# A change to a kernel

A Trainium2 kernel in raw Bass. Each change is traced through the code before it is run; then its result is given, and at the end why.

## The inputs

From the reference program:

~~~python
kernel_name = 'mk_adaln_d2_jaxref_r8_4b4669'
~~~

The reference program's inputs, by name, type and shape:

~~~text
L0_attn_x: float32 [16, 256, 128]
L0_attn_w_q: float32 [128, 1024]
L0_attn_w_kv: float32 [128, 1024]
L0_attn_w_o: float32 [1024, 128]
L0_attn_k_weights: float32 [1, 16, 1, 64]
L0_ffn_norm_weight: float32 [128]
L0_ffn_router_w: float32 [8, 128]
L0_ffn_router_b: float32 [8]
L0_ffn_fc1_w: float32 [8, 512, 128]
L0_ffn_fc1_b: float32 [8, 512]
L0_ffn_fc2_w: float32 [8, 128, 512]
L0_ffn_fc2_b: float32 [8, 128]
L0_c: float32 [16, 128]
L0_wmod: float32 [128, 768]
L1_attn_Wq: float32 [8, 16, 128, 64]
L1_attn_bq: float32 [8, 16, 64]
L1_attn_Wk: float32 [8, 16, 128, 64]
L1_attn_bk: float32 [8, 16, 64]
L1_attn_Wv: float32 [8, 16, 128, 64]
L1_attn_bv: float32 [8, 16, 64]
L1_attn_Wo: float32 [8, 1024, 128]
L1_attn_bo: float32 [8, 128]
L1_attn_ln1_s: float32 [8, 128]
L1_attn_ln1_b: float32 [8, 128]
L1_attn_W1: float32 [8, 128, 512]
L1_attn_b1: float32 [8, 512]
L1_attn_W2: float32 [8, 512, 128]
L1_attn_b2: float32 [8, 128]
L1_attn_ln2_s: float32 [8, 128]
L1_attn_ln2_b: float32 [8, 128]
L1_ffn_Wg: float32 [128, 8]
L1_ffn_We: float32 [8, 128, 128]
L1_ffn_be: float32 [8, 128]
L1_c: float32 [16, 128]
L1_wmod: float32 [128, 768]
~~~

## The kernel

This version passes the check below. Parts that the changes do not touch are left out, as marked.

~~~python
from contextlib import ExitStack
import numpy as np
import concourse.bass as bass
from concourse import mybir
F32 = mybir.dt.float32
F32R = mybir.dt.float32r
BF16 = mybir.dt.bfloat16
I32 = mybir.dt.int32
U32 = mybir.dt.uint32
ALU = mybir.AluOpType
ACT = mybir.ActivationFunctionType
AX = mybir.AxisListType
P = 128
BATCH, SEQ, D = 16, 256, 128
TOKENS = BATCH * SEQ
TILES = TOKENS // P
HEADS, VAL = 16, 64
CH = HEADS * VAL
NC = CH // P
LAYERS = 8
FF = 512
NF = FF // P
EXPERTS = 8
CAP = TOKENS // EXPERTS
MASKED = -1.0e6
MOD_EPS = 1e-5
SA, CA, GA, SB, CB, GB = range(6)
# ... lines 28 to 133 left out
def causal_attention_phase(nc, sem, d, g):
    with ExitStack() as ctx:
        sb = lambda n, s, t=F32: ctx.enter_context(nc.sbuf_tensor(n, s, t))
        ps = lambda n, s: ctx.enter_context(nc.psum_tensor(n, s, F32))
# ... lines 138 to 163 left out
        turn = [ps(f"a_turn{i}", [P, 512]) for i in range(2)]
# ... lines 165 to 192 left out
        def _(act):
# ... lines 194 to 196 left out
            def modulate(b):
                act.wait_ge(c["h_filled"], b + 2)
                act.activation(h[:], misc[:, 0:SEQ], ACT.Identity, bias=g["mod"][:, 0, SA, bass.ds(b, 1)],
                               scale=g["mod"][:, 0, CA, bass.ds(b, 1)]).then_inc(c["h_ready"], 1)
            def drain_q(b, j):
                act.wait_ge(c["q_filled"], 4 * b + j + 2)
                for k in range(2):
                    last = act.activation(q_t[:, 2 * j + k, :], bank[j][:, k * SEQ:(k + 1) * SEQ], ACT.Copy,
                                          scale=g["kw"][:, 2 * j + k:2 * j + k + 1])
# ... lines 206 to 213 left out
            def heads(b, last_turn):
                for p in range(PAIRS + 1):
                    if p < PAIRS:
# ... lines 217 to 220 left out
                        for k in range(2):
                            act.activation(probs[:, s, k, 0:P], pair[s][:, k, 0:P], ACT.Exp,
                                           bias=negmax[:, p, k:k + 1])
# ... lines 224 to 254 left out
        def _(dve):
# ... lines 256 to 266 left out
            def normalise(b):
                dve.wait_ge(c["rstd_ready"], b + 2)
                for i in range(QT):
                    dve.tensor_scalar(xn[:, i, :], g["x"][:, bass.ds(b * QT + i, 1), :], moments[:, i, 0:1], rstd[:, i, :],
                                      ALU.subtract, ALU.mult).then_inc(c["xn_ready"], 1)
# ... lines 272 to 477 left out
def router_phase(nc, sem, d, g):
    with ExitStack() as ctx:
        sb = lambda n, s, t=F32: ctx.enter_context(nc.sbuf_tensor(n, s, t))
        ps = lambda n, s: ctx.enter_context(nc.psum_tensor(n, s, F32))
# ... lines 482 to 500 left out
        w_in, b_in, w_ready, bn_done, stats_ready, var_ready, rstd_ready = (
# ... lines 502 to 530 left out
        def _(act):
            def modulate(n, s):
                act.wait_ge(c["x_turned"], n + 2)
                for k in range(2):
                    cols = slice(k * SEQ, (k + 1) * SEQ)
                    act.activation(h_t[:, s, cols], turned_x[s][:, cols], ACT.Identity, bias=g["mod"][:, 0, SB, bass.ds(2 * n + k, 1)],
                                   scale=g["mod"][:, 0, CB, bass.ds(2 * n + k, 1)]).then_inc(c["h_ready"], 1)
            def turn(n, s, more):
                if more:
                    act.wait_ge(c["logits_filled"], n + 1)
                    modulate(n + 1, 1 - s)
                act.wait_ge(c["h_turned"], n + 2)
                act.wait_ge(c["ms_ready"], n + 1)
                act.wait_ge(c["squared"], GT * n + 1)
                for i in range(GT):
                    act.activation(square[:, i, :], turned_h[s][:, i, :], ACT.Square, scale=float(D) ** -0.5,
                                   accum_out=mean_sq[:, i, :]).then_inc(c["squared"], 1)
# ... lines 548 to 550 left out
        def _(dve):
# ... lines 552 to 554 left out
            def normalise(n, s):
                for i in range(GT):
                    dve.tensor_scalar(xn[:, s, i, :], g["x"][:, bass.ds(n * GT + i, 1), :], moments[:, bass.ds(n * GT + i, 1), 0:1],
                                      rstd[:, bass.ds(n * GT + i, 1)], ALU.subtract, ALU.mult).then_inc(c["xn_ready"], 1)
            def turn(n, s, more):
# ... lines 560 to 576 left out
        def _(pe):
# ... lines 578 to 582 left out
            def turn(n, s, more):
# ... lines 584 to 598 left out
def select_phase(nc, sem, d, g):
    with ExitStack() as ctx:
        sb = lambda n, s, t=F32: ctx.enter_context(nc.sbuf_tensor(n, s, t))
        ps = lambda n, s: ctx.enter_context(nc.psum_tensor(n, s, F32))
        ET = [P, EXPERTS, TILES]
        QB = CAP // P
        VALS = 5
# ... lines 606 to 610 left out
        before = sb("s_before", [P, P], BF16)
# ... lines 612 to 632 left out
        values = sb("s_values", [P, EXPERTS * TILES, QB, VALS], BF16)
# ... lines 634 to 645 left out
        step, prefixed, hot_ready, slotted, split_step = (sem("s_" + n) for n in "step prefixed hot_ready slotted split_step".split())
# ... lines 647 to 802 left out
def experts_phase(nc, sem, d, g):
    with ExitStack() as ctx:
        sb = lambda n, s, t=F32: ctx.enter_context(nc.sbuf_tensor(n, s, t))
        ps = lambda n, s: ctx.enter_context(nc.psum_tensor(n, s, F32))
        QB = CAP // P
        zeros = sb("e_zeros", [P, 8, D])
        bias = sb("e_bias", [LAYERS, 2 * CH])
# ... lines 810 to 814 left out
        w2 = sb("e_w2", [P, EXPERTS, NF, D])
# ... lines 816 to 822 left out
        hid = sb("e_hid", [P, 2, NF, CAP])
# ... lines 824 to 959 left out
def combine_phase(nc, sem, d, g):
    with ExitStack() as ctx:
# ... lines 962 to 981 left out
        def _(act):
            for b in range(BATCH):
                act.activation(diag[:, b, :], g["ident"][:], ACT.Copy, scale=g["mod"][:, 0, GB, b:b + 1]).then_inc(diag_ready, 1)
        @block.vector
        def _(dve):
            for q in range(QX):
                dve.wait_ge(loaded[q], 16)
                dve.wait_ge(gate_filled, q + 1)
                for t in range(8 * q, 8 * q + 8):
                    dve.scalar_tensor_tensor(term[:, t, :], total[:, t, :], g["inv_gates"][:, t:t + 1],
                                             gate[q][:, (t // 2) % 4, :], ALU.mult, ALU.mult).then_inc(term_ready, 1)
# ... lines 993 to 1002 left out
def stack_entry_phase(nc, sem, d, g):
    with ExitStack() as ctx:
        sb = lambda n, s, t=F32: ctx.enter_context(nc.sbuf_tensor(n, s, t))
        ps = lambda n, s: ctx.enter_context(nc.psum_tensor(n, s, F32))
# ... lines 1007 to 1014 left out
        xn_ready, x_turned, state_t_ready = (sem("n_" + n) for n in "xn_ready x_turned state_t_ready".split())
# ... lines 1016 to 1022 left out
        def _(act):
            for n in range(TURNS):
                act.wait_ge(x_turned, n + 1)
                for k in range(2):
                    cols = slice(k * SEQ, (k + 1) * SEQ)
                    last = act.activation(g["state_t"][:, n, cols], turned_x[n % 2][:, cols], ACT.Identity,
                                          bias=g["mod"][:, 1, SA, 2 * n + k:2 * n + k + 1],
                                          scale=g["mod"][:, 1, CA, 2 * n + k:2 * n + k + 1])
                last.then_inc(state_t_ready, 1)
            act.wait_ge(state_t_ready, TURNS)
        @block.vector
        def _(dve):
            tile_moments(dve, g["x"], stats, moments, bn_done, stats_ready)
            for n in range(TURNS):
# ... lines 1037 to 1039 left out
                for i in range(GT):
                    t = n * GT + i
                    dve.tensor_scalar(xn[:, n % 2, i, :], g["x"][:, t, :], moments[:, t, 0:1], rstd[:, t:t + 1],
                                      ALU.subtract, ALU.mult).then_inc(xn_ready, 1)
        @block.tensor
        def _(pe):
            for n in range(TURNS):
                pe.wait_ge(xn_ready, GT * n + GT)
                if n >= 2:
                    pe.wait_ge(state_t_ready, n - 1)
# ... lines 1050 to 1052 left out
def stack_phase(nc, sem, d, g):
    UNIT = 4 * P
    UNITS = LAYERS * (TOKENS // UNIT)
    PER = TOKENS // UNIT
    LN_EPS, Z_EPS, LEAST_SUM = 1e-6, 1e-6, 1e-30
    with ExitStack() as ctx:
        sb = lambda n, s, t=F32: ctx.enter_context(nc.sbuf_tensor(n, s, t))
        ps = lambda n, s: ctx.enter_context(nc.psum_tensor(n, s, F32))
# ... lines 1061 to 1063 left out
        raw_2 = sb("t_raw_2", [P, NF, D])
# ... lines 1065 to 1070 left out
        w2 = sb("t_w2", [P, NF, D])
# ... lines 1072 to 1082 left out
        sum_k = sb("t_sum_k", [P, 2, 2, NC])
        sum_kv = sb("t_sum_kv", [P, 2, 2, NC])
        z_scale = sb("t_z_scale", [P, 2, 2, NC])
# ... lines 1086 to 1092 left out
        y1 = sb("t_y1", [P, UNIT])
        x1 = sb("t_x1", [P, 2, UNIT])
        x1_hi = sb("t_x1_hi", [P, UNIT], F32R)
        x1_lo = sb("t_x1_lo", [P, UNIT], F32R)
        hid = sb("t_hid", [P, NF, UNIT])
        y2 = sb("t_y2", [P, UNIT])
# ... lines 1099 to 1108 left out
        m0 = ps("t_m0", [P, UNIT])
        m1 = ps("t_m1", [P, UNIT])
        names = ("k_filled k_exp k_ready q_filled q_exp q_less_one q_ready v_filled v_drained kv_step scale_ready kv_ready "
                 "ln_ready recip_ready att_ready o_filled y1_ready z1_ready z1_turned bn1_done stats1_ready var1_ready rstd1_ready "
                 "n1_ready n1_turned x1_ready x1_hi_ready x1_split w1_filled hid_ready w2_filled y2_ready z2_ready z2_turned "
                 "bn2_done stats2_ready var2_ready rstd2_ready n2_ready n2_turned state_t_ready x_hi_ready x_split "
                 "w_hi_ready w_ready b3_ready wo_ready w1_hi_ready w1_ready w2_ready "
                 "raw_w_in raw_b_in raw_o_in raw_1_in raw_2_in").split()
        c = {n: sem("t_" + n) for n in names}
        zeroed, const_in, free_seen = sem("t_zeroed"), sem("t_const_in"), sem("t_free_seen")
        block = ctx.enter_context(nc.Block())
        layer_of = lambda u: u >> 3
        place_of = lambda u: u & 7
        KV_STEPS = 4
        def run(eng, step):
            for t in range(4):
# ... lines 1125 to 1131 stand in the diff
            return 0 <= at - lag < UNITS
        def layer_in_range(u):
            layer = layer_of(u)
            if not isinstance(layer, int):
                layer = nc.s_assert_within(layer, 0, LAYERS - 1, skip_runtime_bounds_check_because="units end at 63")
            return layer
        @block.sync
        def _(sp):
            start_counters(sp, c.values())
            sp.sem_inc(c["state_t_ready"], PER)
# ... lines 1142 to 1144 left out
            with sp.Fori(0, LAYERS) as n:
                once, thrice = sp.snap(n + 1), sp.snap(3 * n + 1)
                sp.wait_ge(c["w_ready"], thrice)
                sp.sem_inc(free_seen, 1)
                sp.dma_start(raw_w[:, 0, :], d["wk"][bass.ds(n, 1), :, :].rearrange("a p c -> (a p) c")).then_inc(c["raw_w_in"], 16)
                sp.dma_start(raw_w[:, 1, :], d["wq"][bass.ds(n, 1), :, :].rearrange("a p c -> (a p) c")).then_inc(c["raw_w_in"], 16)
                sp.dma_start(raw_w[:, 2, :], d["wv"][bass.ds(n, 1), :, :].rearrange("a p c -> (a p) c")).then_inc(c["raw_w_in"], 16)
                sp.wait_ge(c["b3_ready"], once)
                sp.sem_inc(free_seen, 1)
                for kind in range(2):
                    for half in range(2):
                        row = 32 * (2 * kind + half)
                        sp.dma_start(raw_b[row:row + 3, :, :],
                                     g["bias_dram"][bass.ds(n, 1), :, kind * CH:(kind + 1) * CH]
# ... lines 1159 to 1161 left out
                sp.dma_start(raw_o[:], d["wo"][bass.ds(n, 1), :, :, :].rearrange("a p k c -> (a p) k c")).then_inc(c["raw_o_in"], 16)
                sp.wait_ge(c["w1_ready"], once)
                sp.sem_inc(free_seen, 1)
                sp.dma_start(raw_1[:], d["w1"][bass.ds(n, 1), :, :].rearrange("a p c -> (a p) c")).then_inc(c["raw_1_in"], 16)
                sp.wait_ge(c["w2_ready"], once)
                sp.sem_inc(free_seen, 1)
                sp.dma_start(raw_2[:], d["w2"][bass.ds(n, 1), :, :, :].rearrange("a p k c -> (a p) k c")).then_inc(c["raw_2_in"], 16)
        @block.tensor
        def _(pe):
            pe.wait_ge(zeroed, 6)
            ident = g["ident"][:]
            def biases(t, q):
                pe.wait_ge(c["k_ready"], 4 * t + q + 1)
                pe.wait_ge(c["q_ready"], 4 * t + q + 1)
                for kind, out in ((0, k_ps), (1, q_ps)):
                    for half in range(2):
                        rows = slice(32 * (2 * kind + half), 32 * (2 * kind + half) + 3)
                        pe.matmul(out[:, half * UNIT:(half + 1) * UNIT], b3[rows, q, :], ones_b[rows, :],
                                  start=True, stop=False, skip_group_check=True)
# ... lines 1181 to 1185 left out
            def keys(t, s, q):
                for half in range(2):
                    last = three_pass(k_ps[:, half * UNIT:(half + 1) * UNIT], 0, 2 * q + half, s, False)
                last.then_inc(c["k_filled"], 1)
            def queries(t, s, q):
                for half in range(2):
                    last = three_pass(q_ps[:, half * UNIT:(half + 1) * UNIT], 1, 2 * q + half, s, False)
                last.then_inc(c["q_filled"], 1)
            def values(t, s, q, half):
                pe.wait_ge(c["v_drained"], 8 * t + 2 * q + half + 1)
                three_pass(v_ps[:], 2, 2 * q + half, s, True).then_inc(c["v_filled"], 1)
            def project(u, s, q):
                pe.wait_ge(c["att_ready"], 4 * u + q + 2)
                if q == 0:
                    pe.wait_ge(c["y1_ready"], u + 1)
                    pe.wait_ge(c["wo_ready"], layer_of(u) + 2)
                for chunk in (2 * q, 2 * q + 1):
# ... lines 1203 to 1299 stand in the diff
            act.wait_ge(const_in, 32)
            def param(u, k):
# ... lines 1302 to 1308 stand in the diff
            def exp_keys(t, q):
                act.wait_ge(c["k_filled"], 4 * t + q + 2)
                act.activation(exp_k[:], k_ps[:], ACT.Exp, bias=-1.0).then_inc(c["k_exp"], 1)
            def exp_queries(t, q):
                act.wait_ge(c["q_filled"], 4 * t + q + 2)
                act.activation(exp_q[:], q_ps[:], ACT.Exp, bias=-1.0).then_inc(c["q_exp"], 1)
            def log_z(u, s, q):
                if q == 0:
                    act.wait_ge(c["scale_ready"], u + 2)
                act.wait_ge(c["att_ready"], 4 * u + q)
                for k in range(2):
                    for n in range(2):
                        chunk, cols = 2 * q + k, slice(n * SEQ, (n + 1) * SEQ)
                        last = act.activation(recip[:, q % 2, k * UNIT + n * SEQ:k * UNIT + (n + 1) * SEQ],
                                              feat_q[:, s, chunk, cols], ACT.Ln, bias=1.0,
                                              scale=z_scale[:, s, n, chunk:chunk + 1])
                last.then_inc(c["ln_ready"], 1)
# ... lines 1326 to 1382 stand in the diff
                    exp_queries(t, 3)
# ... lines 1384 to 1397 stand in the diff
            dve.wait_ge(const_in, 32)
            dve.wait_ge(zeroed, 6)
            def swap_bias(layer):
                dve.wait_ge(c["raw_b_in"], 64 * layer + 65)
                dve.tensor_copy(b3[:], raw_b[:]).then_inc(c["b3_ready"], 1)
            def swap(layer, k):
                dve.wait_ge(c["w_hi_ready"], 3 * layer + k + 2)
                dve.tensor_tensor(w_lo[:, k, :], raw_w[:, k, :], w_hi[:, k, :].bitcast(F32), ALU.subtract).then_inc(c["w_ready"], 1)
            def feature_k(t, s, q):
                dve.wait_ge(c["k_exp"], 4 * t + q + 2)
                if not isinstance(t, int) or 4 * t + q >= 1:
                    dve.wait_ge(c["v_drained"], 8 * t + 2 * q - 1)
                for k in range(2):
                    for n in range(2):
                        cols = slice(k * UNIT + n * SEQ, k * UNIT + (n + 1) * SEQ)
                        last = dve.scalar_tensor_tensor(feat_k[:, q % 2, cols], exp_k[:, cols], 1.0, k_ps[:, cols], ALU.min, ALU.max,
                                                        accum_out=sum_k[:, s, n, 2 * q + k:2 * q + k + 1])
                last.then_inc(c["k_ready"], 1)
            def values(t, s, q, k):
                if k == 0:
                    dve.wait_ge(c["k_ready"], 4 * t + q + 2)
                dve.wait_ge(c["v_filled"], 8 * t + 2 * q + k + 2)
                for n in range(2):
                    last = dve.tensor_tensor_reduce(junk[:, n, :], v_ps[:, n * SEQ:(n + 1) * SEQ],
# ... lines 1422 to 1432 stand in the diff
                dve.tensor_tensor(kv_all[:], sum_kv[:, s, :, :], kv_bias[:], ALU.add).then_inc(c["kv_step"], 1)
                dve.reciprocal(inv_sum[:], least[:]).then_inc(c["kv_step"], 1)
                dve.wait_ge(c["kv_step"], KV_STEPS * u + 5)
                dve.scalar_tensor_tensor(neg_mean[:, s, :, :], kv_all[:], -1.0, inv_sum[:], ALU.mult, ALU.mult).then_inc(c["kv_ready"], 1)
            def feature_q(t, s, q):
                dve.wait_ge(c["q_exp"], 4 * t + q + 2)
                dve.tensor_scalar(exp_q[:], exp_q[:], 1.0, -1.0, ALU.min, ALU.add).then_inc(c["q_less_one"], 1)
                dve.wait_ge(c["q_less_one"], 4 * t + q + 2)
                dve.scalar_tensor_tensor(feat_q[:, s, 2 * q:2 * q + 2, :], exp_q[:].rearrange("p (k t) -> p k t", k=2), 1.0,
                                         q_ps[:].rearrange("p (k t) -> p k t", k=2), ALU.add, ALU.max).then_inc(c["q_ready"], 1)
            def attention(u, s, q):
                if q == 0:
                    dve.wait_ge(c["kv_ready"], u + 2)
                dve.wait_ge(c["recip_ready"], 4 * u + q + 2)
                for k in range(2):
                    for n in range(2):
                        chunk, cols = 2 * q + k, slice(n * SEQ, (n + 1) * SEQ)
                        last = dve.tensor_scalar(feat_q[:, s, chunk, cols], recip[:, q % 2, k * UNIT + n * SEQ:k * UNIT + (n + 1) * SEQ],
                                                 -1.0, neg_mean[:, s, n, chunk:chunk + 1], ALU.add, ALU.mult)
                last.then_inc(c["att_ready"], 1)
            def layernorm_stats(u, j, bank, turned, bn_done, stats_ready):
                dve.wait_ge(turned, u + 2)
                for i in range(4):
                    dve.bn_stats(stats[:, j, i, :], bank[:, i * P:(i + 1) * P]).then_inc(bn_done, 1)
                dve.wait_ge(bn_done, 4 * u + 5)
                dve.memset(carrier[:, j:j + 1], 0.0)
                for i in range(4):
                    dve.bn_aggr(moments[:, j, i, :], stats[:, j, i, :]).then_inc(stats_ready, 1)
            def normalise(u, j, bank, out, rstd_ready, ready):
                dve.wait_ge(rstd_ready, u + 2)
# ... lines 1463 to 1535 stand in the diff
            pool.memset(ones_b[:], 1.0).then_inc(zeroed, 1)
            pool.memset(b3[:], 0.0).then_inc(zeroed, 1)
            pool.memset(raw_b[:], 0.0).then_inc(zeroed, 1)
            pool.memset(ln_eps[:], LN_EPS).then_inc(zeroed, 1)
            pool.memset(carrier[:], 0.0).then_inc(zeroed, 1)
            pool.memset(pool_carrier[:], 0.0).then_inc(zeroed, 1)
# ... lines 1542 to 1544 left out
            def copy(out, in_):
                return pool.tensor_scalar(out, in_, 1.0, 0.0, ALU.mult, ALU.add)
            def swap_wo(layer):
                pool.wait_ge(c["raw_o_in"], 16 * layer + 17)
                carry(0)
                copy(wo[:], raw_o[:]).then_inc(c["wo_ready"], 1)
            def swap_w1(layer):
                pool.wait_ge(c["raw_1_in"], 16 * layer + 17)
                carry(1)
                copy(w1_hi[:], raw_1[:]).then_inc(c["w1_hi_ready"], 1)
                pool.wait_ge(c["w1_hi_ready"], layer + 2)
                pool.tensor_tensor(w1_lo[:], raw_1[:], w1_hi[:].bitcast(F32), ALU.subtract).then_inc(c["w1_ready"], 1)
            def swap_w2(layer):
                pool.wait_ge(c["raw_2_in"], 16 * layer + 17)
                carry(2)
                copy(w2[:], raw_2[:]).then_inc(c["w2_ready"], 1)
            def rstd_of(u, j, stats_ready, var_ready, rstd_ready):
                pool.wait_ge(stats_ready, 4 * u + 5)
                pool.tensor_tensor(var_eps[:, j, :, :], moments[:, j, :, 1:2], ln_eps[:].unsqueeze(2), ALU.add).then_inc(var_ready, 1)
                pool.wait_ge(var_ready, u + 2)
                pool.tensor_tensor(rstd[:, j, :, :], var_eps[:, j, :, :], g["neghalf"][:, 0:4].unsqueeze(2), ALU.pow).then_inc(rstd_ready, 1)
            def split_x(t, s):
# ... lines 1567 to 1585 stand in the diff
            for t in range(4):
                step(t, t)
            with pool.Fori(0, LAYERS - 1) as layer:
# ... lines 1589 to 1603 stand in the diff
def stack_exit_phase(nc, sem, d, g):
    with ExitStack() as ctx:
        GT = 4
        TURNS = TILES // GT
        gated = ctx.enter_context(nc.sbuf_tensor("x_gated", [P, 2, GT * P], F32))
        turned = [ctx.enter_context(nc.psum_tensor(f"x_turned{i}", [P, GT, D], F32)) for i in range(2)]
# ... lines 1610 to 1612 left out
        def _(act):
            for n in range(TURNS):
                if n >= 2:
                    act.wait_ge(turned_back, n - 1)
                for k in range(2):
                    last = act.activation(gated[:, n % 2, k * SEQ:(k + 1) * SEQ], g["state_t"][:, n, k * SEQ:(k + 1) * SEQ],
                                          ACT.Copy, scale=g["mod"][:, 1, GA, 2 * n + k:2 * n + k + 1])
# ... lines 1620 to 1636 left out
def top2_phase(nc, sem, d, g):
    with ExitStack() as ctx:
        sb = lambda n, s, t=F32: ctx.enter_context(nc.sbuf_tensor(n, s, t))
        ps = lambda n, s: ctx.enter_context(nc.psum_tensor(n, s, F32))
# ... lines 1641 to 1674 left out
        bias = sb("m_bias", [P, 2, GT, D])
# ... lines 1676 to 1690 left out
        def _(sp):
            start_counters(sp, c.values())
# ... lines 1693 to 1700 left out
        def _(pool):
# ... lines 1702 to 1706 left out
            with pool.Fori(0, TURNS // 2) as m:
                for s in range(2):
                    n = 2 * m + s
                    x = g["x"][:, bass.ds(n * GT, GT), :]
                    for k in range(2):
# ... lines 1712 to 1716 left out
                        pool.tensor_tensor(part, part, bias[:, s, 2 * k:2 * k + 2, :], ALU.add).then_inc(c["added"], 1)
                        pool.wait_ge(c["added"], 2 * (2 * n + k) + 3)
                        pool.tensor_tensor(part, part,
                                           gate_row[:, bass.ds(2 * n + k, 1), :].broadcast_to([P, 2, D]), ALU.mult).then_inc(c["gated"], 1)
# ... lines 1721 to 1724 left out
        def _(act):
            act.wait_ge(w_in, 32)
            act.activation(w_hi[:], w_raw[:], ACT.Copy).then_inc(w_hi_ready, 1)
            for b in range(BATCH):
                act.activation(diag[:, b, :], g["ident"][:], ACT.Copy, scale=g["mod"][:, 1, GB, b:b + 1]).then_inc(diag_ready, 1)
# ... lines 1730 to 1732 left out
            def modulate(n, s):
                act.wait_ge(c["h_filled"], n + 2)
                for k in range(2):
                    cols = slice(k * SEQ, (k + 1) * SEQ)
                    act.activation(h[:, cols], h_ps[:, cols], ACT.Identity, bias=g["mod"][:, 1, SB, bass.ds(2 * n + k, 1)],
                                   scale=g["mod"][:, 1, CB, bass.ds(2 * n + k, 1)]).then_inc(c["h_ready"], 1)
                act.wait_ge(c["h_ready"], 2 * n + 3)
                act.activation(h_hi[:, s, :], h[:], ACT.Copy).then_inc(c["h_hi_ready"], 1)
            def turn(n, s, more):
                act.wait_ge(c["shifted"], n + 2)
                act.activation(exps[:], rest[:], ACT.Exp).then_inc(c["exp_ready"], 1)
                if more:
                    modulate(n + 1, 1 - s)
                act.wait_ge(c["weights_turned"], n + 2)
                act.activation(weights_t[:], wt_ps[:], ACT.Copy).then_inc(c["weights_t_ready"], 1)
                act.wait_ge(c["bias_filled"], n + 2)
                act.wait_ge(c["x_added"], n + 1)
                act.activation(bias[:, s, :, :], bias_ps[:], ACT.Copy).then_inc(c["bias_ready"], 1)
            modulate(0, 0)
            paired_turns(act, TURNS, turn)
        @block.vector
        def _(dve):
            tile_moments(dve, g["x"], stats, moments, bn_done, stats_ready)
            dve.wait_ge(w_hi_ready, 1)
            dve.tensor_tensor(w_lo[:], w_raw[:], w_hi[:].bitcast(F32), ALU.subtract).then_inc(w_split, 1)
            def normalise(n):
                for i in range(GT):
                    dve.tensor_scalar(xn[:, i, :], g["x"][:, bass.ds(n * GT + i, 1), :], moments[:, bass.ds(n * GT + i, 1), 0:1],
                                      rstd[:, bass.ds(n * GT + i, 1)], ALU.subtract, ALU.mult).then_inc(c["xn_ready"], 1)
# ... lines 1762 to 1819 left out
            def turn(n, s, more):
                gates(n)
                if more:
                    normalise(n + 1)
                mix(n, s, 0)
                mix(n, s, 1)
                if more:
                    split_h(n + 1, 1 - s)
                mix(n, s, 2)
                mix(n, s, 3)
# ... lines 1830 to 1836 left out
        def _(pe):
# ... lines 1838 to 1857 left out
            def turn(n, s, more):
# ... lines 1859 to 1981 left out
~~~

## The check

Each version is built for the chip and then run in the instruction-level simulator with its race detector on. The run must end, and the outputs must be finite and agree with the reference within bounds. A version can fail by a data race, a semaphore race, a deadlock, NaN or inf, wrong values, a read of memory that it has not written, or a refusal by the build. The simulator fills memory that was never written with NaN and refuses most reads of bytes that still belong to an earlier tile. The race detector takes semaphore waits and drains, with what follows from them, as order. Queue order serves between TensorE's matmuls and transposes, except in the row-tile case below; on another engine it does not order a compute instruction's write after an earlier compute instruction's read, whatever the distance. It also counts as data races, when nothing orders them, two engines on one PSUM bank and 32-partition quadrant, reads included; two matmuls from different row tiles of one tiling mode into one bank and quadrant; and two Pool instructions in which different Q7 cores both read or both write the same 16 partitions, the cores being counted from each operand's start partition. A wait on an engine's compute instruction covers its earlier compute instructions. Most reads of SBUF or PSUM bytes last written under another tensor's name are refused, padding included.

## Change 1, to the kernel above

~~~diff
--- before.py
+++ after.py
@@ -1125,7 +1125,7 @@
                 step(t, t)
             with eng.Fori(0, LAYERS - 1) as layer:
                 for i in range(4, 12):
-                    step(layer * PER + i, 4 + i, closing=layer + 1 if i == 7 else None)
+                    step(layer * PER + i, 4 + i, closing=layer + 1 if i == 7 else None, opening=layer + 1 if i == 8 else None)
             for t in range(UNITS - 4, UNITS + 4):
                 step(t, t)
         def active(at, lag):
@@ -1203,97 +1203,99 @@
                     last = pe.matmul(o_ps[:], wo[:, chunk, :], feat_q[:, s, chunk, :], start=(chunk == 0), stop=(chunk == NC - 1),
                                      skip_group_check=True)
                 last.then_inc(c["o_filled"], 1)
-            def first_feed_forward(t, j):
+            def first_feed_forward(u, j):
                 bank, cols = (m1, m0)[j % 2], slice(j * P, (j + 1) * P)
                 if j == 0:
-                    pe.wait_ge(c["x1_split"], t - 3 + 2)
-                    pe.wait_ge(c["w1_ready"], layer_of(t - 3) + 2)
+                    pe.wait_ge(c["x1_split"], u + 2)
+                    pe.wait_ge(c["w1_ready"], layer_of(u) + 2)
                 else:
-                    pe.wait_ge(c["hid_ready"], 4 * (t - 3) + max(j, 1))
+                    pe.wait_ge(c["hid_ready"], 4 * u + max(j, 1))
                 pe.matmul(bank[:], w1_hi[:, cols], x1_hi[:], start=True, stop=False)
                 pe.matmul(bank[:], w1_hi[:, cols], x1_lo[:], start=False, stop=False)
                 pe.matmul(bank[:], w1_lo[:, cols], x1_hi[:], start=False, stop=True).then_inc(c["w1_filled"], 1)
+            def second_feed_forward(u, follows):
+                pe.wait_ge(c["hid_ready"], 4 * u + 5)
+                pe.wait_ge(c["w2_ready"], layer_of(u) + 2)
+                if follows:
+                    pe.wait_ge(c["state_t_ready"], u - 1 + 2 + PER)
+                for j in range(NF):
+                    last = pe.matmul(m0[:], w2[:, j, :], hid[:, j, :], start=(j == 0), stop=(j == NF - 1))
+                last.then_inc(c["w2_filled"], 1)
             def turn(bank, y, turned):
                 for i in range(4):
                     last = pe.transpose(bank[:, i * P:(i + 1) * P], y[:, i * P:(i + 1) * P], ident)
                 last.then_inc(turned, 1)
-            def step(t, at, closing=None):
-                s = at % 2
+            def step(t, at, closing=None, opening=None):
+                s, r = at % 2, 1 - at % 2
                 A, B, C, Dn, E = (active(at, k) for k in range(5))
+                if C:
+                    project(t - 2, s, 1)
+                if Dn:
+                    pe.wait_ge(c["n1_ready"], 4 * (t - 3) + 5)
+                    turn(m1, y1, c["n1_turned"])
                 if A:
-                    pe.wait_ge(c["x_split"], t + 2)
-                    pe.wait_ge(c["w_ready"], 3 * layer_of(t) + 2)
                     pe.wait_ge(c["b3_ready"], layer_of(t) + 2)
                     biases(t, 0)
-                    keys(t, s, 0)
+                    pe.wait_ge(c["x_split"], t + 2)
                     pe.wait_ge(c["w_ready"], 3 * layer_of(t) + 3)
                     queries(t, s, 0)
-                if E:
-                    pe.wait_ge(c["hid_ready"], 4 * (t - 4) + 5)
-                    pe.wait_ge(c["w2_ready"], layer_of(t - 4) + 2)
-                    if active(at, 5):
-                        pe.wait_ge(c["state_t_ready"], t - 5 + 2 + PER)
-                    for j in range(NF):
-                        last = pe.matmul(m0[:], w2[:, j, :], hid[:, j, :], start=(j == 0), stop=(j == NF - 1))
-                    last.then_inc(c["w2_filled"], 1)
+                    keys(t, s, 0)
+                if B:
+                    values(t - 1, r, 3, 0)
+                if Dn:
+                    first_feed_forward(t - 3, 0)
+                if C:
+                    project(t - 2, s, 2)
+                    project(t - 2, s, 3)
+                if B:
+                    values(t - 1, r, 3, 1)
+                if Dn:
+                    if E:
+                        pe.wait_ge(c["y2_ready"], t - 4 + 2)
+                    first_feed_forward(t - 3, 1)
                 if A:
+                    biases(t, 1)
                     pe.wait_ge(c["w_ready"], 3 * layer_of(t) + 4)
                     values(t, s, 0, 0)
-                if C:
-                    project(t - 2, s, 3)
+                    keys(t, s, 1)
+                    queries(t, s, 1)
                 if Dn:
-                    first_feed_forward(t, 0)
+                    first_feed_forward(t - 3, 2)
                 if A:
                     values(t, s, 0, 1)
                 if Dn:
-                    if E:
-                        pe.wait_ge(c["y2_ready"], t - 4 + 2)
-                    first_feed_forward(t, 1)
-                    first_feed_forward(t, 2)
-                    first_feed_forward(t, 3)
+                    first_feed_forward(t - 3, 3)
+                if B:
+                    project(t - 1, r, 0)
+                if E:
+                    pe.wait_ge(c["z2_ready"], t - 4 + 2)
+                    if Dn:
+                        pe.wait_ge(c["hid_ready"], 4 * (t - 3) + 5)
+                    turn(m0, y2, c["z2_turned"])
+                if A:
+                    values(t, s, 1, 0)
+                    biases(t, 2)
+                    queries(t, s, 2)
                 if C:
                     pe.wait_ge(c["z1_ready"], t - 2 + 2)
                     if Dn:
                         pe.wait_ge(c["hid_ready"], 4 * (t - 3) + 4)
                     turn(m1, y1, c["z1_turned"])
                 if A:
-                    biases(t, 1)
-                    keys(t, s, 1)
-                if E:
-                    pe.wait_ge(c["z2_ready"], t - 4 + 2)
-                    if Dn:
-                        pe.wait_ge(c["hid_ready"], 4 * (t - 3) + 5)
-                    turn(m0, y2, c["z2_turned"])
-                if A:
-                    queries(t, s, 1)
-                    values(t, s, 1, 0)
-                    values(t, s, 1, 1)
-                if B:
-                    project(t - 1, 1 - s, 0)
-                if A:
-                    biases(t, 2)
                     keys(t, s, 2)
-                    queries(t, s, 2)
-                    values(t, s, 2, 0)
-                if C:
-                    pe.wait_ge(c["n1_ready"], 4 * (t - 2) + 5)
-                    turn(m1, y1, c["n1_turned"])
-                if B:
-                    project(t - 1, 1 - s, 1)
-                if A:
-                    values(t, s, 2, 1)
-                    biases(t, 3)
-                    keys(t, s, 3)
                 if E:
                     pe.wait_ge(c["n2_ready"], 4 * (t - 4) + 5)
                     turn(m0, y2, c["n2_turned"])
                 if A:
+                    values(t, s, 1, 1)
+                if Dn:
+                    second_feed_forward(t - 3, E)
+                if A:
+                    values(t, s, 2, 0)
+                    biases(t, 3)
+                    keys(t, s, 3)
                     queries(t, s, 3)
-                    values(t, s, 3, 0)
-                if B:
-                    project(t - 1, 1 - s, 2)
-                if A:
-                    values(t, s, 3, 1)
+                    values(t, s, 2, 1)
             run(pe, step)
         @block.scalar
         def _(act):
@@ -1302,7 +1304,12 @@
                 return params[:, bass.ds(layer_in_range(u), 1), k]
             def split_x(t, s):
                 act.wait_ge(c["state_t_ready"], t + 2)
+                if not isinstance(t, int) or t >= 2:
+                    act.wait_ge(c["v_filled"], 8 * (t - 2) + 9)
                 act.activation(x_hi[:, s, :].unsqueeze(1), g["state_t"][:, bass.ds(place_of(t), 1), :], ACT.Copy).then_inc(c["x_hi_ready"], 1)
+            def first_gelu(u, j):
+                act.wait_ge(c["w1_filled"], 4 * u + j + 2)
+                act.activation(hid[:, j, :], (m1, m0)[j % 2][:], ACT.Gelu_apprx_tanh, bias=param(u, 1 + j)).then_inc(c["hid_ready"], 1)
             def swap(layer, k):
                 act.wait_ge(c["raw_w_in"], 48 * layer + 49)
                 act.activation(w_hi[:, k, :], raw_w[:, k, :], ACT.Copy).then_inc(c["w_hi_ready"], 1)
@@ -1326,57 +1333,68 @@
             def exp_z(u, q):
                 act.wait_ge(c["ln_ready"], 4 * u + q + 2)
                 act.activation(recip[:, q % 2, :], recip[:, q % 2, :], ACT.Exp, scale=-1.0).then_inc(c["recip_ready"], 1)
-            def step(t, at, closing=None):
-                s = at % 2
+            def step(t, at, closing=None, opening=None):
+                s, r = at % 2, 1 - at % 2
                 A, B, C, Dn, E = (active(at, k) for k in range(5))
                 if at == 0:
                     act.preload_act_table_set("natural_log_exp_and_others")
                     for k in range(3):
                         swap(0, k)
                     split_x(0, 0)
+                if Dn:
+                    act.wait_ge(c["n1_turned"], t - 3 + 2)
+                    act.activation(x1[:, r, :], m1[:], ACT.Identity, bias=param(t - 3, 7), scale=param(t - 3, 6)).then_inc(c["x1_ready"], 1)
                 if C:
-                    log_z(t - 2, s, 3)
+                    exp_z(t - 2, 2)
+                if A:
+                    exp_queries(t, 0)
+                if C:
+                    exp_z(t - 2, 3)
+                if B:
+                    log_z(t - 1, r, 0)
                 if A:
                     exp_keys(t, 0)
-                if C:
-                    exp_z(t - 2, 3)
-                if A:
-                    exp_queries(t, 0)
                 if E:
                     act.wait_ge(c["w2_filled"], t - 4 + 2)
                     act.activation(y2[:], m0[:], ACT.Gelu_apprx_tanh, bias=param(t - 4, 5)).then_inc(c["y2_ready"], 1)
+                if Dn:
+                    first_gelu(t - 3, 0)
                 if C:
                     act.wait_ge(c["o_filled"], 4 * (t - 2) + 5)
                     act.activation(y1[:], o_ps[:], ACT.Gelu_apprx_tanh, bias=param(t - 2, 0)).then_inc(c["y1_ready"], 1)
+                if opening is not None:
+                    act.wait_ge(c["v_filled"], 8 * (t - 1) + 9)
+                    swap(opening, 2)
                 if Dn:
-                    for j in range(NF):
-                        act.wait_ge(c["w1_filled"], 4 * (t - 3) + j + 2)
-                        act.activation(hid[:, j, :], (m1, m0)[j % 2][:], ACT.Gelu_apprx_tanh, bias=param(t - 3, 1 + j)).then_inc(c["hid_ready"], 1)
+                    first_gelu(t - 3, 1)
                 if A or B:
                     act.preload_act_table_set("natural_log_exp_and_others")
                 if B:
-                    log_z(t - 1, 1 - s, 0)
+                    exp_z(t - 1, 0)
                 if A:
                     exp_keys(t, 1)
+                    exp_queries(t, 1)
+                if Dn:
+                    first_gelu(t - 3, 2)
+                    first_gelu(t - 3, 3)
+                if A or B:
+                    act.preload_act_table_set("natural_log_exp_and_others")
                 if B:
-                    exp_z(t - 1, 0)
+                    log_z(t - 1, r, 1)
+                    exp_z(t - 1, 1)
                 if A:
-                    exp_queries(t, 1)
-                    if at != UNITS - 1:
-                        split_x(t + 1, 1 - s)
-                if B:
-                    log_z(t - 1, 1 - s, 1)
+                    exp_queries(t, 2)
+                if E:
+                    act.wait_ge(c["n2_turned"], t - 4 + 2)
+                    act.activation(g["state_t"][:, bass.ds(place_of(t - 4), 1), :], m0[:].unsqueeze(1), ACT.Identity,
+                                   bias=param(t - 4, 9), scale=param(t - 4, 8)).then_inc(c["state_t_ready"], 1)
                 if A:
                     exp_keys(t, 2)
-                    exp_queries(t, 2)
                 if B:
-                    exp_z(t - 1, 1)
-                if C:
-                    act.wait_ge(c["n1_turned"], t - 2 + 2)
-                    act.activation(x1[:, s, :], m1[:], ACT.Identity, bias=param(t - 2, 7), scale=param(t - 2, 6)).then_inc(c["x1_ready"], 1)
-                if B:
-                    log_z(t - 1, 1 - s, 2)
+                    log_z(t - 1, r, 2)
                 if A:
+                    if at != UNITS - 1:
+                        split_x(t + 1, r)
                     exp_keys(t, 3)
                     if closing is not None:
                         swap(closing, 0)
@@ -1384,14 +1402,7 @@
                     if closing is not None:
                         swap(closing, 1)
                 if B:
-                    exp_z(t - 1, 2)
-                if E:
-                    act.wait_ge(c["n2_turned"], t - 4 + 2)
-                    act.activation(g["state_t"][:, bass.ds(place_of(t - 4), 1), :], m0[:].unsqueeze(1), ACT.Identity,
-                                   bias=param(t - 4, 9), scale=param(t - 4, 8)).then_inc(c["state_t_ready"], 1)
-                if closing is not None:
-                    act.wait_ge(c["v_filled"], 8 * t + 9)
-                    swap(closing, 2)
+                    log_z(t - 1, r, 3)
             run(act, step)
         @block.vector
         def _(dve):
@@ -1422,11 +1433,12 @@
                                                     feat_k[:, q % 2, k * UNIT + n * SEQ:k * UNIT + (n + 1) * SEQ], 1.0, 0.0,
                                                     ALU.mult, ALU.add, sum_kv[:, s, n, 2 * q + k:2 * q + k + 1])
                 last.then_inc(c["v_drained"], 1)
+            def scale_sums(u, s):
+                dve.wait_ge(c["k_ready"], 4 * u + 5)
+                dve.tensor_scalar(z_scale[:, s, :, :], sum_k[:, s, :, :], 1.0 / Z_EPS, None, ALU.mult).then_inc(c["scale_ready"], 1)
             def finish_sums(u, s):
-                dve.wait_ge(c["k_ready"], 4 * u + 5)
                 dve.wait_ge(c["v_drained"], 8 * u + 9)
                 layer_bv = bv_all[:, bass.ds(layer_in_range(u), 1), :].broadcast_to([P, 2, NC])
-                dve.tensor_scalar(z_scale[:, s, :, :], sum_k[:, s, :, :], 1.0 / Z_EPS, None, ALU.mult).then_inc(c["scale_ready"], 1)
                 dve.tensor_tensor(kv_bias[:], sum_k[:, s, :, :], layer_bv, ALU.mult).then_inc(c["kv_step"], 1)
                 dve.tensor_scalar(least[:], sum_k[:, s, :, :], LEAST_SUM, None, ALU.max).then_inc(c["kv_step"], 1)
                 dve.wait_ge(c["kv_step"], KV_STEPS * u + 3)
@@ -1463,73 +1475,74 @@
                 for i in range(4):
                     dve.tensor_scalar(out[:, i * P:(i + 1) * P], bank[:, i * P:(i + 1) * P], moments[:, j, i, 0:1], rstd[:, j, i, :],
                                       ALU.subtract, ALU.mult).then_inc(ready, 1)
-            def step(t, at, closing=None):
-                s = at % 2
+            def step(t, at, closing=None, opening=None):
+                s, r = at % 2, 1 - at % 2
                 A, B, C, Dn, E = (active(at, k) for k in range(5))
                 if at == 0:
                     swap_bias(0)
                     for k in range(3):
                         swap(0, k)
+                if C:
+                    attention(t - 2, s, 1)
                 if B:
-                    finish_sums(t - 1, 1 - s)
-                if A:
-                    feature_k(t, s, 0)
+                    values(t - 1, r, 2, 0)
+                if Dn:
+                    normalise(t - 3, 0, m1, y1, c["rstd1_ready"], c["n1_ready"])
+                if B:
+                    feature_k(t - 1, r, 3)
+                    if opening is not None:
+                        swap_bias(opening)
+                        swap(opening, 0)
+                    feature_q(t - 1, r, 3)
+                    if opening is not None:
+                        swap(opening, 1)
+                    scale_sums(t - 1, r)
+                    values(t - 1, r, 2, 1)
+                if Dn:
+                    dve.wait_ge(c["x1_ready"], t - 3 + 2)
+                    dve.tensor_copy(x1_hi[:], x1[:, r, :]).then_inc(c["x1_hi_ready"], 1)
                 if C:
+                    attention(t - 2, s, 2)
                     attention(t - 2, s, 3)
                 if A:
                     feature_q(t, s, 0)
-                    values(t, s, 0, 0)
+                if B:
+                    values(t - 1, r, 3, 0)
+                if A:
+                    feature_k(t, s, 0)
+                if B:
+                    values(t - 1, r, 3, 1)
                 if E:
                     dve.wait_ge(c["y2_ready"], t - 4 + 2)
                     dve.tensor_tensor(y2[:], y2[:], x1[:, s, :], ALU.add).then_inc(c["z2_ready"], 1)
+                if B:
+                    finish_sums(t - 1, r)
+                if opening is not None:
+                    swap(opening, 2)
+                if A:
+                    values(t, s, 0, 0)
+                if B:
+                    attention(t - 1, r, 0)
+                if A:
+                    feature_k(t, s, 1)
+                    values(t, s, 0, 1)
+                    feature_q(t, s, 1)
+                if E:
+                    layernorm_stats(t - 4, 1, m0, c["z2_turned"], c["bn2_done"], c["stats2_ready"])
                 if C:
                     dve.wait_ge(c["y1_ready"], t - 2 + 2)
                     dve.tensor_tensor(y1[:].unsqueeze(1), y1[:].unsqueeze(1), g["state_t"][:, bass.ds(place_of(t - 2), 1), :],
                                       ALU.add).then_inc(c["z1_ready"], 1)
                 if A:
-                    values(t, s, 0, 1)
+                    values(t, s, 1, 0)
+                if E:
+                    normalise(t - 4, 1, m0, y2, c["rstd2_ready"], c["n2_ready"])
                 if C:
                     layernorm_stats(t - 2, 0, m1, c["z1_turned"], c["bn1_done"], c["stats1_ready"])
                 if A:
-                    feature_k(t, s, 1)
-                if E:
-                    layernorm_stats(t - 4, 1, m0, c["z2_turned"], c["bn2_done"], c["stats2_ready"])
-                if A:
-                    values(t, s, 1, 0)
-                    feature_q(t, s, 1)
+                    feature_q(t, s, 2)
                     values(t, s, 1, 1)
-                if B:
-                    attention(t - 1, 1 - s, 0)
-                if C:
-                    normalise(t - 2, 0, m1, y1, c["rstd1_ready"], c["n1_ready"])
-                if A:
                     feature_k(t, s, 2)
-                    values(t, s, 2, 0)
-                    feature_q(t, s, 2)
-                if B:
-                    attention(t - 1, 1 - s, 1)
-                if A:
-                    values(t, s, 2, 1)
-                if E:
-                    normalise(t - 4, 1, m0, y2, c["rstd2_ready"], c["n2_ready"])
-                if C:
-                    dve.wait_ge(c["x1_ready"], t - 2 + 2)
-                    dve.tensor_copy(x1_hi[:], x1[:, s, :]).then_inc(c["x1_hi_ready"], 1)
-                if A:
-                    feature_k(t, s, 3)
-                    if closing is not None:
-                        swap_bias(closing)
-                        swap(closing, 0)
-                    values(t, s, 3, 0)
-                    feature_q(t, s, 3)
-                    if closing is not None:
-                        swap(closing, 1)
-                if B:
-                    attention(t - 1, 1 - s, 2)
-                if A:
-                    values(t, s, 3, 1)
-                    if closing is not None:
-                        swap(closing, 2)
             run(dve, step)
         @block.gpsimd
         def _(pool):
@@ -1567,19 +1580,20 @@
                 pool.wait_ge(c["x_hi_ready"], t + 2)
                 pool.tensor_tensor(x_lo[:, s, :].unsqueeze(1), g["state_t"][:, bass.ds(place_of(t), 1), :],
                                    x_hi[:, s, :].bitcast(F32).unsqueeze(1), ALU.subtract).then_inc(c["x_split"], 1)
-            def step(t, at):
-                s = at % 2
+            def step(t, at, closing=None, opening=None):
+                s, r = at % 2, 1 - at % 2
+                C, Dn, E = (active(at, k) for k in (2, 3, 4))
                 if at == 0:
                     split_x(0, 0)
-                if active(at, 2):
+                if Dn:
+                    pool.wait_ge(c["x1_hi_ready"], t - 3 + 2)
+                    pool.tensor_tensor(x1_lo[:], x1[:, r, :], x1_hi[:].bitcast(F32), ALU.subtract).then_inc(c["x1_split"], 1)
+                if E:
+                    rstd_of(t - 4, 1, c["stats2_ready"], c["var2_ready"], c["rstd2_ready"])
+                if C:
                     rstd_of(t - 2, 0, c["stats1_ready"], c["var1_ready"], c["rstd1_ready"])
-                if active(at, 4):
-                    rstd_of(t - 4, 1, c["stats2_ready"], c["var2_ready"], c["rstd2_ready"])
                 if active(at, 0) and at != UNITS - 1:
-                    split_x(t + 1, 1 - s)
-                if active(at, 2):
-                    pool.wait_ge(c["x1_hi_ready"], t - 2 + 2)
-                    pool.tensor_tensor(x1_lo[:], x1[:, s, :], x1_hi[:].bitcast(F32), ALU.subtract).then_inc(c["x1_split"], 1)
+                    split_x(t + 1, r)
             swap_wo(0)
             swap_w1(0)
             swap_w2(0)
@@ -1589,15 +1603,14 @@
                 t0 = layer * PER
                 for i in range(4, 12):
                     t = t0 + i
+                    step(t, 4 + i)
                     if i == 9:
                         pool.wait_ge(c["o_filled"], 4 * (t - 2) + 5)
                         swap_wo(layer + 1)
-                    if i == 11:
-                        pool.wait_ge(c["w1_filled"], 4 * (t - 4) + 5)
+                    if i == 10:
+                        pool.wait_ge(c["w1_filled"], 4 * (t - 3) + 5)
                         swap_w1(layer + 1)
-                    step(t, 4 + i)
-                    if i == 11:
-                        pool.wait_ge(c["w2_filled"], t - 4 + 2)
+                        pool.wait_ge(c["w2_filled"], t - 3 + 2)
                         swap_w2(layer + 1)
             for t in range(UNITS - 4, UNITS + 4):
                 step(t, t)
~~~

### Trace

1. Hunks in order.
 - `run`: adds `opening=layer + 1 if i == 8`.
 - PE: `first_feed_forward(u, j)`, new `second_feed_forward`, and a new order. The Dn transpose into m1 moves to the next step, values(3,·) of t-1 and project 1..3 move, and queries come before keys.
 - ACT: `split_x` gains a `v_filled` wait; new `first_gelu`; new order. exp_z lags into the next step, and x1 is written in Dn with slot r.
 - DVE: `scale_sums` is split from `finish_sums`; feature_k/q 3 and values 2,3 move into the next step; swaps move to `opening`.
 - Pool: x1_lo moves to Dn; the order changes; swap_wo/w1/w2 come after step.

2. Counters start at 1 (`start_counters`), so a wait for n + 2 means n+1 increments. state_t_ready additionally starts with PER. `closing` is at i==7, step t = layer*8+7, the last unit of a layer. `opening` is at i==8, t = 8(layer+1).

3. Does each step's PE order fit DVE's? biases(t,0) waits `k_ready >= 4t+1` and `q_ready >= 4t+1`, i.e. 4t increments, so feature_k(t-1,3) and feature_q(t-1,3) must be done. DVE does these in step t under B, after values(t-1,2,0) and normalise(t-3). PE before biases in step t: project(t-2,1) needs att_ready 4(t-2)+2 increments, which is attention(t-2,1), first on DVE. turn(m1, y1, n1_turned) needs normalise(t-3). DVE's values(t-1,2,0) needs v_filled 8(t-1)+5 increments, issued at the previous step's end. PE's previous step ended with values(2,1), which waits `v_drained >= 8t+2q+half+1` = 8(t-1)+6, i.e. 5 increments, values(2,0) on DVE. DVE does that in step t, after attention(t-2,1), which needs recip_ready 4(t-2)+2, exp_z(t-2,1), done by ACT in step t-1. No cycle.

4. normalise(t-3) waits rstd1_ready, which Pool does in step t-1. Its bn1 stats are DVE step t-1. ACT's first action in step t is x1 after n1_turned; PE turn follows project(t-2,1), which waits only on DVE. Closed.

5. feature_k(t-1,3) needs k_exp 4(t-1)+4: ACT exp_keys(·,3) in step t-1, after split_x(t), whose new wait is `v_filled >= 8(t-1... )`. With call split_x(t+1) in step t, argument t+1: `v_filled >= 8(t-1)+9`, so 8t increments, all values of unit t-1, done by PE mid step t before first_feed_forward(·,1). Does PE reach those without ACT's split_x? Yes; they precede exp_keys(t,3). feature_k(t-1,3) also waits v_drained 8(t-1)+2*3-1 = 8(t-1)+5, i.e. 8(t-1)+4 increments: values(q=1) both drained, in step t-1. Feat_k slot q%2=1 last read by values(1,1). Good. For feature_k(t,0): v_drained 8t-1, i.e. 8(t-1)+6 increments, values(2,1), slot 0, earlier on DVE. feature_k(t,1): 8t+1, 8t increments: values(t-1,3,1), done before. feature_k(t,2): 8t+3 → 8t+2, values(t,0,1) done. Good.

6. DVE after feature_k(t-1,3): `swap_bias(opening)` waits raw_b_in, then writes b3. Its readers biases(t-1,3) on PE finished before k_filled/q_filled; q matmul bias reads follow those of k. feature_k waits k_exp, whose k_filled comes from keys, issued after both biases. PE wait covers earlier instructions. Good. swap(opening,0) writes w_lo[0] whose readers are keys(t-1,3); ordered through k_filled. swap(opening,1) after feature_q(t-1,3): q_filled through q_exp. swap(opening,2) after values(t-1,3,1), which waits v_filled of all 8. Good.

7. ACT swaps: `swap(closing,0)` writes w_hi[0] after exp_keys(t,3); readers keys finished. The second swap follows the exp_queries(t,3) shown at line 1383. swap(opening,2) waits `v_filled >= 8(t-1)+9`, all values of t-1. But PE values(t-1,3,1) is issued before first_feed_forward(t-3,1). ACT before swap: y1 gelu waits o_filled 4(t-2)+4, project(t-2,3), before values(3,1). Good. Then PE values(t,0,0) waits w_ready 3*layer+4, DVE swap 2, before which DVE waits z2 only after y2_ready. Fine. queries(t,0) waits `3*layer_of(t)+3`: two swaps, w_ready 0 and 1; DVE swap(opening,1) precedes. keys no longer wait on +2, but +3 implies it.
 raw_w and raw_b loads: SP waits w_ready 3n+1 and b3_ready n+1, done. SP waits in order w, b3, wo, w1, w2; load for layer n+1 after those of layer n. Fine.

8. x_hi/x_lo overwriting. Pool split_x writes x_lo[s] for t+1 after x_hi_ready, which follows ACT's v_filled wait, so the keys, queries and values of t-1 are past (all values of t-1 come after keys(t-1,3) on PE). Transitive order is carried. Integer tail t≥2 taken. For t=1 the slot is fresh. x_hi read by Pool in split_x(t-1): ACT must be ordered after Pool's read of x_hi[s]; PE's x_split wait precedes its values, so v_filled carries it.

9. split_x(t+1) reads state_t after `state_t_ready >= t+1+2`, which starts at 1+PER: it needs unit t+1-8 stored. In step t, ACT stores t-4; t-7 is earlier. The state_t write at t-4 overwrites place read by DVE z1 of t-4 and split_x(t-4). DVE z1(t-4) at step t-2; carried via z1→x1→...→n2. Pool split_x(t-4): x_split through PE. Closed.

10. m0/m1 banks. Order on PE in step t:
 - n1 turn → m1 (t-3). Previous m1 use: z1_turned(t-3) in step t-1, read by stats and normalise on DVE; n1_ready waits 4(t-3)+4, all four. Good.
 - ff(t-3,0) writes m1: waits x1_split(t-3), through Pool, DVE, x1_ready, i.e. ACT read of m1. Good.
 - ff(t-3,1) writes m0: `hid_ready 4u+1`, i.e. 4u increments, previous unit's four; and y2_ready(t-4), ACT read of m0 after second_feed_forward(t-4), in step t-1. Good.
 - ff 2 in m1: hid_ready 4u+2 → 4u+1 gelu 0 done. ff 3 in m0: 4u+3 → gelu 1 done.
 - z2 turn → m0: needs hid 4u+4, gelu 3. z1 turn → m1: hid 4u+3, gelu 2. Good.
 - n2 turn → m0: after n2_ready by DVE. second_ff(t-3) → m0: waits `state_t_ready >= t-4+2+PER`, starting at 1+PER: t-3 increments, so units to t-4 stored. Good.

11. The y2 turn reads and writes: ACT y2 write of t-4 in step t against n2 turn of t-5 reading y2 in step t-1: w2_filled is later on PE, so ordered. DVE normalise writes y2 after z2_turned via stats. y1: ACT writes y1(t-2) in step t; PE n1 turn of t-3 reads y1 earlier in step t. ACT waited n1_turned. PE project(t-2,0) waits y1_ready `u+1`, u increments: y1(t-3), reader of o_ps. Good: project q=0 of t-1 in step t waits y1(t-2).

12. hid: ff's gelu 0 of u overwrites hid[0] read by second_ff(u-1): w2_filled awaited by the y2 gelu just before in ACT. At u=0 nothing. x1[r]: slot for u=t-3, 1-at%2 matches (t-3)%2. E reads x1[:, s] for t-4, parity s. Overwrite at step t of x1[r] by t-3 against x1 reads of t-5 by DVE z2 in step t-1: n2-side ordering reaches ACT through n2_turned(t-5). x1_hi: DVE writes t-3 against ff(t-4) readers; DVE waited y2_ready? In step t-1 DVE's z2 waited only t-5. However stats(t-3) in step t-1 waited z1_turned(t-3), after PE's hid wait and ff(t-4,3). Ordered. Pool x1_lo follows x1_hi. Good.

13. recip slots. log_z(u,q) waits att_ready 4u+q, i.e. 4u+q-1 increments: attention(u,q-2) done. In step t ACT: exp_z(t-2,2) then exp_queries(t,0), needing q_filled(4t+1): PE queries(t,0) after biases(t,0), needing feature_q(t-1,3), DVE, before attention(t-2,2). No cycle. log_z(t-1,0) waits att 4(t-1) → 4(t-1)-1 increments, attention(t-2,2), later on DVE than scale_sums: fine; exp_z(t-2,3) reads slot 1, separate. log_z(t-1,1) waits attention(t-2,3), early. log_z(·,2) at step end waits att 4u+1 increments, attention(t-1,0): DVE mid step, needing exp_z(t-1,0) and finish_sums. log_z(t-1,3) waits attention(t-1,1), which DVE executes at the start of step t+1: needs exp_z(t-1,1), done. DVE's end of step t: feature_k(t,2) needs exp_keys(t,2), earlier. Good.

14. feat_q[s] for unit t: feature_q(t,0) writes chunk 0,1 of slot s while project(t-2,·) reads. DVE must be ordered after project(t-2,0): PE queries(t,0) follows project(t-2,0,1) only. feature_q(t,1) writes chunks 2,3, read by project(t-2,1): before. feature_q(t,2) reads project(t-2,2), before queries(t,2). ACT log_z(t-2) reads feat_q, carried by recip. Good. z_scale[r] of t-1 against log_z(t-3): attention(t-3,3) waited. sum_k[s] of t: accum written by feature_k(t,0) against scale_sums(t-2), DVE's own reads; k_ready and other waits lie between. neg_mean likewise. scale_sums waits k_ready 4u+4 increments, its own feature_k.

15. DVE write-after-read of sum_k[s] from finish_sums(t-2): kv_step waits to +5 cover it. exp_q: ACT exp_queries(t,q) waits q_filled, PE biases waited q_ready of the previous. exp_k by k_ready alike. k_ps/q_ps closed by biases.

16. DVE: does feature_q(t,0) before feature_k(t,0) suit ACT's order? ACT: exp_queries 0, exp_z(t-2,3), log_z(t-1,0), exp_keys 0. DVE: attention(t-2,3) before feature_q(t,0), needs exp_z(t-2,3). ACT's log_z(t-1,0) needs attention(t-2,2) and scale_sums: earlier. Good. Then PE biases(t,1) needs feature_k(t,0), behind values(t-1,3,0): PE values(3,0) issued after keys(0). values(t-1,3,0) waits v_drained 8(t-1)+6, values(2,1), DVE earlier. Then PE ff(t-3,0) needs x1_split: DVE x1_hi before attention. PE project(t-2,3) OK. values(3,1) OK. ff1 needs y2(t-4): ACT after exp_keys 0. OK.
 PE then values(t,0,0) before keys 1; needs drained 3,1 fine. queries 1 OK. ff2 needs gelu 0. values(0,1) waits values(t,0,0) drained on DVE, before attention(t-1,0)... DVE finish_sums then values: after z2, which needs y2. OK. project(t-1,0) needs attention(t-1,0): exp_z(t-1,0) on ACT after gelu 1, needs ff1. OK; y1(t-2) OK.
 z2 turn needs hid gelu 3: ACT after exp_keys 1, exp_queries 1: PE done. ff3 needs gelu 1. OK. values(1,0): waits values(0,1) drained: DVE after feature_k 1. biases(t,2): needs feature_q(t,1). Then queries 2; z1 turn needs DVE z1, after stats(t-4) needing z2_turned. OK. keys 2; n2 turn: DVE normalise(t-4) after values(1,0), Pool rstd2 first. OK. values(1,1) needs values(1,0) drained. biases 3 needs feature_q 2, feature_k 2: exp_keys 2 on ACT after state write, after n2_turned: PE earlier. exp_queries 2 before it. values(2,0) waits values(1,1) drained, before feature_k 2. OK.

17. Pool waits after step: i=9, t; o_filled 4(t-2)+4, unit t-2 = 8L+7, the last of the layer; project(t-2,3) in step t. wo needed by project of 8L+8 in step 8L+9 same step: `wo_ready` wait at PE project(t-1,0). Step t = 8L+9, t-1 = 8L+8. Pool step t blocks first: rstd_of(t-4) needs z2_turned, which PE issues after project(t-1,0). project(t-1,0) waits `wo_ready >= layer_of(8L+8)+2` = L+3, i.e. L+2 increments, including swap_wo(L+1).

18. Index check: in the stack loop at i=9, t = t0+9 = 8L+9, active(t, lag E) true, so Pool's step(t) contains rstd_of(t-4, stats2): `pool.wait_ge(stats_ready, 4*u+5)` for u = 8L+5. DVE stats(t-4) waits z2_turned(t-4), and PE's `turn(m0, y2, c["z2_turned"])` comes after `project(t - 1, r, 0)` in PE order. Project(8L+8, 0) waits on wo_ready from swap_wo(L+1), which Pool issues only after step(t). The cycle is Pool → DVE → PE → Pool. Does project's layer wait apply to t-1 = 8L+8? `project(u,...)`: `layer_of(u) + 2`, u>>3 = L+1, yes with q == 0. Initial value 1 and swap_wo(0) give L+2 after swap_wo(L); L+3 is required. Before the change project(t-1,0) had the same wait, but swap_wo stood before step(t).

19. For w1 at i=10: ff(t-3 = 8L+7) in step t, next needed in step 8L+11, fine; w2 likewise.

20. The first trip L=0, t=9 meets it: PE stands at wo_ready ≥ 3 with value 2; Pool stands at stats2 for unit 5; DVE stands at z2_turned for unit 5. Pool's earlier instructions supply nothing further; no other wo_ready source is printed. Forecast: hang at step 9, on every schedule; nothing found that is met earlier.

Verdict before the run: it deadlocks (chance of passing: 4 in 100).

### Result

The version deadlocked.

~~~text
DeadlockException: Deadlock detected!
simulate(): machine quiescent with 26 timeline(s) still parked — deadlock:
  core 0 I-10886: parked on SemWait { wait: SyncWait { sync_type: semaphore, id: 215, ant_name: Some("t_z2_turned"), wait_mode: sem_ge_reg, wait_value: None, wait_reg: Some("DVE_tmp_10299") }, receive_overhead_ns: 7 }
  core 0 I-12194: parked on SemWait { wait: SyncWait { sync_type: semaphore, id: 213, ant_name: Some("t_stats2_ready"), wait_mode: sem_ge_reg, wait_value: None, wait_reg: Some("Pool_tmp_12163") }, receive_overhead_ns: 35 }
[cut]
~~~

## Trying a fix

Step 18 found it: `t_z2_turned` parks DVE's stats and `t_stats2_ready` parks Pool's `rstd_of`; the rest is cut. `swap_wo` cannot return before `step`, since `project(t-2,3)` follows `first_feed_forward(t-3,0)`, which needs `x1_split`. It belongs between `x1_lo` and `rstd_of`.

~~~diff
--- before.py
+++ after.py
@@ -1589,4 +1589,7 @@
                     pool.wait_ge(c["x1_hi_ready"], t - 3 + 2)
                     pool.tensor_tensor(x1_lo[:], x1[:, r, :], x1_hi[:].bitcast(F32), ALU.subtract).then_inc(c["x1_split"], 1)
+                if opening is not None:
+                    pool.wait_ge(c["o_filled"], 4 * (t - 2) + 5)
+                    swap_wo(opening)
                 if E:
                     rstd_of(t - 4, 1, c["stats2_ready"], c["var2_ready"], c["rstd2_ready"])
@@ -1604,8 +1607,5 @@
                 for i in range(4, 12):
                     t = t0 + i
-                    step(t, 4 + i)
-                    if i == 9:
-                        pool.wait_ge(c["o_filled"], 4 * (t - 2) + 5)
-                        swap_wo(layer + 1)
+                    step(t, 4 + i, opening=layer + 1 if i == 9 else None)
                     if i == 10:
                         pool.wait_ge(c["w1_filled"], 4 * (t - 3) + 5)
~~~

Pool now supplies `x1_split`, waits for the old layer's last projection, swaps `wo`, and only then waits for stats. PE can pass `project(t-1,0)` and reach the z2 turn. The w1 and w2 swaps still follow `step` at i == 10, where PE needs nothing further from Pool. Counts and space are unchanged. The remaining risk is a race that the early hang hid, or the unprinted `carry`; a pass is the likelier end. Chance of passing: 83 in 100.

The patched version passed the check.

The pass confirms the place: Pool raises `x1_split`, swaps `wo`, then waits for stats. The patch cures the fault; it was not run on a chip. It gives up only the move of `swap_wo` behind Pool's whole step, so Pool's `rstd_of` calls wait behind that swap once a layer. The `w1` and `w2` swaps need no mending. The pass does not prove each hunk alone, and the body of `carry` stays unseen.

## Why change 1 failed

A weight swap must stand before any wait on its own engine that depends, through other engines, on the new weight. The rule comes from the code's waits. The original kernel was protected by `swap_wo` standing before `step(t, 4 + i)`: its `o_filled` wait could be met there, because nothing ahead of `project(t - 2, s, 3)` on PE needed Pool's step t.

The Trainium skill's page "Debugging Trainium Hangs" names unsatisfiable semaphore waits as a cause of hangs, so a chip would hang too (not run).

The trace in hindsight. Steps 17, 18 and 20 decided it, and they hold. Two remarks are too wide. Step 1 says queries come before keys, which holds only for q = 0 and q = 2. Step 8 says all values of t-1 come after `keys(t-1,3)` on PE, but only `values(2,1)` and the two `values(3,·)` do; the closure stands, because the `v_filled` wait counts all eight. Step 16 passes `project(t-1,0)` on its attention and y1 needs alone; steps 17 and 18 supply the missing `wo_ready` wait. Steps 6 and 7 lean on the left-out body of `three_pass` for who reads `w_lo` and `w_hi`, and step 7's load order for `wo` on left-out lines. The hang settles none of the race closures in steps 8 to 15 by itself; the patched version, which leaves those lines alone, passed the simulator.

To carry over. When engine steps are reordered, recheck each weight swap placed before or after a whole step: it must precede every wait on its own engine that depends, through other engines, on the swapped weight, and follow whatever work its own wait needs.
